# A change to a kernel

A Trainium2 kernel in raw Bass. Each change is traced through the code before it is run; then its result is given, and at the end why.

## The inputs

From the reference program:

~~~python
kernel_name = 'mk_perceiver_d2_seqx_r4_3cf217'
~~~

The reference program's inputs, by name, type and shape:

~~~text
x: float32 [128, 32, 256]
ctx_1024: float32 [128, 257, 256]
mask_BxSxS2_ik1: int32 [128, 32, 257]
L0_xattn_Wq: float32 [256, 256]
L0_xattn_bq: float32 [256]
L0_xattn_Wk: float32 [256, 256]
L0_xattn_bk: float32 [256]
L0_xattn_Wv: float32 [256, 256]
L0_xattn_bv: float32 [256]
L0_xattn_Wo: float32 [256, 256]
L0_xattn_bo: float32 [256]
L0_attn_W_in: float32 [512, 256]
L0_attn_conv_w: float32 [256, 3]
L0_attn_W_x: float32 [96, 256]
L0_attn_W_dt: float32 [256, 64]
L0_attn_b_dt: float32 [256]
L0_attn_A_log: float32 [256, 16]
L0_attn_D_param: float32 [256]
L0_attn_W_C: float32 [256, 16]
L0_attn_W_out: float32 [256, 256]
L0_ffn_w1: float32 [1024, 256]
L0_ffn_b1: float32 [1024]
L0_ffn_w2: float32 [256, 1024]
L0_ffn_b2: float32 [256]
L1_xattn_Wq: float32 [256, 256]
L1_xattn_Wk: float32 [256, 256]
L1_xattn_Wv: float32 [256, 256]
L1_xattn_Wo: float32 [256, 256]
L1_attn_w_qkv: float32 [256, 768]
L1_attn_w_proj: float32 [256, 256]
L1_attn_b_proj: float32 [256]
L1_ffn_switch_w: float32 [256, 8]
L1_ffn_switch_b: float32 [8]
L1_ffn_w1: float32 [8, 256, 1024]
L1_ffn_b1: float32 [8, 1024]
L1_ffn_w2: float32 [8, 1024, 256]
L1_ffn_b2: float32 [8, 256]
~~~

## The kernel

This version passes the check below. Parts that the changes do not touch are left out, as marked.

~~~python
from contextlib import ExitStack
import numpy as np
import concourse.bass as bass
from concourse import mybir
F32 = mybir.dt.float32
F16 = mybir.dt.float16
F8 = mybir.dt.float8e4
BF16 = mybir.dt.bfloat16
I32 = mybir.dt.int32
U32 = mybir.dt.uint32
ALU = mybir.AluOpType
ACT = mybir.ActivationFunctionType
AX = mybir.AxisListType
P = 128
D = 256
NB, T, S2 = 128, 32, 257
TOK = NB * T
NT = TOK // P
H, DH = 16, 16
GB = P // T
C = D // P
EPS = 1e-5
WS = 64.0
PS = 4096.0
BIG = 3.0e38
def wait(eng, sem, value):
    if isinstance(value, int) and value <= 0:
        return
    eng.wait_ge(sem, value)
# ... lines 30 to 32 left out
class Space:
    def __init__(self, nc, ctx, name):
        self.nc, self.ctx, self.name, self.numbers = nc, ctx, name, []
        ctx.callback(self.clear)
    def clear(self):
        if not self.numbers:
            return
        with self.nc.Block() as block:
            @block.sync
            def _(sync):
                first = None
                for n in sorted(self.numbers) + [None]:
                    if first is None:
                        first = last = n
                    elif n is not None and n == last + 1:
                        last = n
                    else:
                        sync.sem_clear(range(first, last + 1))
                        first = last = n
    def sb(self, name, shape, dt):
        return self.ctx.enter_context(self.nc.sbuf_tensor(f"{self.name}_{name}", shape, dt))
    def ps(self, name, shape, dt=F32):
        return self.ctx.enter_context(self.nc.psum_tensor(f"{self.name}_{name}", shape, dt))
    def sem(self, name):
# ... lines 57 to 130 stand in the diff
        ctxp = [(sb(f"ctxh{n}", [P, GB, C, S2], F16), sb(f"ctxl{n}", [P, GB, C, S2], F16)) for n in range(2)]
        mraw = sb("mraw", [P, GB, S2], I32)
        keep = [sb(f"keep{n}", [P, GB, S2], F32) for n in range(2)]
        xn = sb("xn", [P, D], F32)
# ... lines 135 to 163 left out
        SC = 0.25 / (WS * WS)
        PXS = 1.0 if soft else PS
        const_in, bias_ready, px_zeroed = sem("const_in"), sem("bias_ready"), sem("px_zeroed")
        ctx_in = [sem(f"ctx_in{n}") for n in range(2)]
# ... lines 168 to 174 stand in the diff
        k_mm, k_hi, k_lo = sem("k_mm"), sem("k_hi"), sem("k_lo")
        v_mm, v_hi, v_lo = sem("v_mm"), sem("v_hi"), sem("v_lo")
# ... lines 177 to 183 left out
        block = ctx.enter_context(nc.Block())
# ... lines 185 to 203 left out
        def _(sync):
            if soft:
                for t, k in ((bq, "q"), (bk, "k"), (bv, "v")):
                    sync.dma_start(t[:], d[pre + "b" + k]).then_inc(const_in, 16)
                sync.dma_start(bo[:], d[pre + "bo"].rearrange("(a n) -> a n", a=1).to_broadcast([P, D]))\
                    .then_inc(const_in, 16)
            def load(i, gp):
                g = i * 2 + gp
                wait(sync, ctx_split, g - 1)
                sync.dma_start(ctx32[gp][:], d["ctxT"][bass.ds(g, 1)].rearrange("a p j c s -> (a p) j c s"))\
                    .then_inc(ctx_in[gp], 16)
                if soft:
                    wait(sync, mask_used, g)
                    src = d["mask"][bass.ds(g * GB, GB)].rearrange("j q k -> q j k")
                    for h in range(4):
                        sync.dma_start(mraw[32 * h:32 * h + 32], src).then_inc(mask_in, 16)
            def body(i):
                for gp in range(2):
                    load(i, gp)
            run(sync, body)
        @block.gpsimd
        def _(pool):
# ... lines 226 to 230 left out
            def split(i, gp):
                g = i * 2 + gp
                hi, lo = ctxp[gp]
# ... lines 234 to 259 left out
            def norm(i, c):
# ... lines 261 to 279 left out
            def body(i):
                for c in range(8):
                    gp, j = c // 4, c % 4
                    if started(i, c, 1):
                        norm(i, c)
# ... lines 285 to 289 left out
            norm(LASTI, 8)
        @block.tensor
# ... lines 292 to 298 stand in the diff
            def queries(i, gp):
                g = i * 2 + gp
                pe.wait_ge(xn_lo, g + 1)
                for h in range(C):
                    last = mm_split(pe, psA[:, h * P:(h + 1) * P],
                                    [both(W["q"], lambda w: w[:, c, h * P:(h + 1) * P]) for c in range(C)],
                                    [both(xnp, lambda x: x[:, c, :]) for c in range(C)], True, True)
                last.then_inc(q_mm, 1)
            def row257(i, gp):
# ... lines 308 to 314 left out
                mm_split(pe, psA[0:96, :], [both(xk, lambda x: x[:, c, :]) for c in range(C)],
                         [both(W["v"], lambda w: w[:, c, :]) for c in range(C)], True, True).then_inc(vx_mm, 1)
# ... lines 317 to 325 left out
            def transpose257(i, c):
# ... lines 327 to 333 left out
                pe.transpose(psX, px[jp][:], con["ident"][:]).then_inc(pxT_mm, 1)
# ... lines 335 to 366 left out
            def pv257(i, c):
# ... lines 368 to 371 left out
                for j in ((c - 3) % GB, (c - 2) % GB):
                    for half in range(C):
                        at = ((j % 2) * C + half) * P
# ... lines 375 to 472 left out
        def _(act):
# ... lines 474 to 516 left out
            def probs(i, c):
                b, n, j = i * 8 + (c - 1), (c - 1) % 2, (c - 1) % GB
                if soft:
                    act.wait_ge(nm_ready, b + 1)
                    for h in range(4):
                        last = act.activation(prob[n][:, h, :], prob[n][:, h, :], ACT.Exp, bias=nm[n][:, h:h + 1],
                                              scale=SC, accum_out=sm[n][:, h:h + 1])
                    last.then_inc(exp_done, 1)
                else:
# ... lines 526 to 529 left out
                    act.activation(dst, psSx[:, 4 * j:4 * j + 4].unsqueeze(1).to_broadcast([P, 3, 4]), ACT.Sigmoid,
                                   scale=SC)
# ... lines 532 to 573 left out
        def _(dve):
            if soft:
                dve.wait_ge(const_in, 64)
                for t in (bq, bk, bv):
                    dve.tensor_scalar(t[:], t[:], WS, None, ALU.mult).then_inc(bias_ready, 1)
            else:
                for t in (bq, bk, bv):
                    dve.memset(t[:], 0.0).then_inc(bias_ready, 1)
            dve.wait_ge(bias_ready, 3)
# ... lines 583 to 589 stand in the diff
                dve.tensor_tensor(xnp[1][:].rearrange("p c t -> p (c t)"), psA,
                                  xnp[0][:].rearrange("p c t -> p (c t)"), ALU.subtract).then_inc(xn_lo, 1)
            def lo_q(i, gp):
                g = i * 2 + gp
                dve.wait_ge(q_hi, g + 1)
                for h in range(C):
                    last = dve.scalar_tensor_tensor(qp[1][:, h, :], psA[:, h * P:(h + 1) * P], bq[:, h:h + 1],
                                                    qp[0][:, h, :], ALU.add, ALU.subtract)
                last.then_inc(q_lo, 1)
            def lo_257(i, gp):
# ... lines 600 to 604 left out
                dve.tensor_tensor(vx3[32:64, :], psA[32:64, :], vx3[32:64, :], ALU.subtract).then_inc(vx_lo, 1)
                dve.wait_ge(vx_lo, g + 1)
                wait(dve, o_full, (g - 1) * 2)
                dve.tensor_tensor(vxm[gp][:], vx3[:].unsqueeze(1).to_broadcast([96, GB, D]),
                                  con["vmask"][:], ALU.mult).then_inc(vxm_ready, 1)
# ... lines 610 to 613 left out
            def softmax_max(i, c):
# ... lines 615 to 623 left out
                dve.scalar_tensor_tensor(prob[n][:, :, 256],
                                         keep[gp][:, j, 256:257].to_broadcast([P, 4]), NEG,
                                         psSx[:, 4 * j:4 * j + 4], ALU.add, ALU.min).then_inc(s_min, 1)
# ... lines 627 to 668 left out
            def extract(i, c):
# ... lines 670 to 673 left out
                src = psO[:].rearrange("p (n h t) -> p n h t", h=4, t=T)
# ... lines 675 to 748 left out
            extract(LASTI, 9)
# ... lines 750 to 763 stand in the diff
        xn = sb("xn", [P, D], F32)
# ... lines 765 to 767 left out
        psX = ps("psX", [P, 512])
# ... lines 769 to 775 stand in the diff
        block = ctx.enter_context(nc.Block())
        LASTI = NI - 1
        def run(eng, body):
            body(0)
            with eng.Fori(1, LASTI) as i:
# ... lines 781 to 787 left out
        def _(sync):
            sync.dma_start(w2[:], d["L0_ffn_w2"].rearrange("(k p) o -> p k o", p=P)).then_inc(const_in, 16)
            sync.dma_start(b1[:], d["L0_ffn_b1"]).then_inc(const_in, 16)
            sync.dma_start(b2[:], d["L0_ffn_b2"].rearrange("(a n) -> a n", a=1).to_broadcast([P, D])).then_inc(const_in, 16)
        @block.tensor
# ... lines 793 to 799 stand in the diff
                last.then_inc(xnT_mm, 1)
            def hidden(i, c, k):
                gp = c // SPAN
                pe.wait_ge(xn_lo, i * 8 + (gp + 1) * SPAN)
                done = i * 16 + (gp * HC + k)
                wait(pe, h_done, done - 3)
                prods = [p for cc in range(C) for p in split_products(
                    (W1[0][:, cc, k * P:(k + 1) * P], W1[1][:, cc, k * P:(k + 1) * P]),
# ... lines 808 to 835 left out
        def _(act):
            act.wait_ge(const_in, 48)
            def hi_xn(i, c):
                n, gp, t = i * 8 + c, (c // SPAN) % 2, c % SPAN
                act.wait_ge(xnT_mm, n + 1)
                wait(act, h_mm, (i * 2 + c // SPAN - 1) * HC)
                act.activation(xnp[gp][0][:, :, t * P:(t + 1) * P], psX[:, 0:D].rearrange("p (c t) -> p c t", c=C),
                               ACT.Copy).then_inc(xn_hi, 1)
            def relu(i, c, k):
                gp = c // SPAN
                done = i * 16 + (gp * HC + k)
                wait_apart(act, h_mm, done + 1, act_passed)
# ... lines 848 to 861 left out
        def _(dve):
            dve.wait_ge(const_in, 48)
            dve.tensor_copy(w2q[:], w2[:], saturate=False).then_inc(wq_ready, 1)
            dve.tensor_copy(b2q[:], b2[:]).then_inc(wq_ready, 1)
            def lo_xn(i, c):
                n, gp, t = i * 8 + c, (c // SPAN) % 2, c % SPAN
                dve.wait_ge(xn_hi, n + 1)
                dve.tensor_tensor(xnp[gp][1][:, :, t * P:(t + 1) * P], psX[:, 0:D].rearrange("p (c t) -> p c t", c=C),
                                  xnp[gp][0][:, :, t * P:(t + 1) * P], ALU.subtract).then_inc(xn_lo, 1)
# ... lines 871 to 877 stand in the diff
                wait(dve, x_done, n - 1)
                dve.tensor_tensor(y16[c % 2][:], psY[c % 2][:, 0:D], b2q[:], ALU.add).then_inc(y_done, 1)
                dve.wait_ge(y_done, n + 1)
                row = xres[:, bass.ds(n * D, D)]
                dve.tensor_tensor(row, row, y16[c % 2][:], ALU.add).then_inc(x_done, 1)
# ... lines 883 to 892 left out
                        residual(i, c)
# ... lines 894 to 900 stand in the diff
    YS = 1.0 / 32
    with ExitStack() as ctx:
        sp = Space(nc, ctx, "m0")
        sb, ps, sem = sp.sb, sp.ps, sp.sem
        pre = "L0_attn_"
        Win = (sb("winh", [P, C, 2 * D], F16), sb("winl", [P, C, 2 * D], F16))
# ... lines 907 to 913 stand in the diff
        xn = sb("xn", [P, 2, D], F32)
# ... lines 915 to 931 left out
        b_dram = nc.dram_tensor("m0_b", (2, NS * ST), F32, kind="Internal").ap()
# ... lines 933 to 939 stand in the diff
        bp_out, bbc_in = [sem(f"bp_out{n}") for n in range(2)], [sem(f"bbc_in{n}") for n in range(2)]
# ... lines 941 to 946 left out
        block = ctx.enter_context(nc.Block())
# ... lines 948 to 955 left out
        def flat(t):
            return t[:].rearrange("p c t -> p (c t)")
        @block.sync
        def _(sync):
            for t, k in ((conv_w, "conv_w"), (b_dt, "b_dt"), (d_par, "D_param"), (a_log, "A_log")):
                sync.dma_start(t[:], d[pre + k]).then_inc(const_in, 16)
            def spread_b(i, c):
                n, turn = i * U + c, c % 2
                wait_apart(sync, bp_done, n + 1, sync_passed)
                sync.dma_start(b_dram[turn].rearrange("(n t) -> n t", n=NS), bp[turn][R:R + NS, :])\
                    .then_inc(bp_out[turn], 16)
                wait_apart(sync, bp_out[turn], (i * 2 + c // 2 + 1) * 16, sync_passed)
                wait_apart(sync, bx_done, (n - 1) * 2, sync_passed)
                sync.dma_start(Bbc[turn][:].rearrange("p n t -> p (n t)"),
                               b_dram[turn].rearrange("(a n) -> a n", a=1).to_broadcast([P, NS * ST]))\
                    .then_inc(bbc_in[turn], 16)
            def body(i):
                for c in range(U):
                    spread_b(i, c)
            run(sync, body)
        @block.gpsimd
        def _(pool):
            for h in range(C):
                pool.memset(A[h][:], 0.0).then_inc(zeroed, 1)
            def drive(i, c, h):
                n = i * U + c
                pool.wait_ge(bbc_in[c % 2], (i * 2 + c // 2 + 1) * 16)
                pool.wait_ge(u_done, n + 1)
                wait(pool, s_mm, n * 2 + (h - 1))
                pool.tensor_tensor(S[h][:], Bbc[c % 2][:], u[c % U][:, h, :].unsqueeze(1).to_broadcast([P, NS, ST]),
                                   ALU.mult).then_inc(bx_done, 1)
            drive(0, 0, 0)
            def body(i):
                for c in range(U):
                    drive(i, c, 1)
                    if exists(i, c, 1):
                        drive(i + (c + 1) // U, (c + 1) % U, 0)
            run(pool, body)
        @block.tensor
        def _(pe):
            def products(out, lhs, rhs):
                prods = [p for a, b in zip(lhs, rhs) for p in split_products(a, b)]
                for m, (a, b) in enumerate(prods):
                    last = pe.matmul(out, a, b, start=m == 0, stop=m == len(prods) - 1)
                return last
            def part(pair, f):
# ... lines 1002 to 1008 stand in the diff
                        last = pe.transpose(psX[:, k * ST + t * P:k * ST + (t + 1) * P], xn[:, t, k * P:(k + 1) * P],
                                            con["ident"][:])
                last.then_inc(xnT_mm, 1)
# ... lines 1012 to 1035 left out
            def dt_c(i, c):
# ... lines 1037 to 1040 left out
                for rows, out, done in ((slice(0, R), psDt, dt_mm), (slice(R, 96), psCm, c_mm)):
# ... lines 1042 to 1046 left out
                    last.then_inc(done, 1)
# ... lines 1048 to 1173 left out
        def _(dve):
            dve.wait_ge(rate_exp, 1)
            dve.tensor_scalar(rate[:], rate[:], -1.0, None, ALU.mult).then_inc(rate_ready, 1)
            def ln(i, c):
# ... lines 1178 to 1184 stand in the diff
                dve.tensor_tensor(flat(xnp[1]), psX[:], flat(xnp[0]), ALU.subtract).then_inc(xn_lo, 1)
            def conv(i, c):
# ... lines 1187 to 1190 left out
                src = [psC[:, h * ST:(h + 1) * ST].rearrange("p (b t) -> p b t", t=T) for h in range(C)]
                for h in range(C):
                    dve.tensor_scalar(bt[h], src[h], conv_w[:, h, 1:2], None, ALU.mult).then_inc(cv_step, 1)
                for k, (to, fr) in enumerate(((slice(1, T), slice(0, T - 1)), (slice(0, T - 1), slice(1, T)))):
                    for h in range(C):
                        dve.wait_ge(cv_step, n * 6 + (2 * k + h + 1))
                        dve.scalar_tensor_tensor(bt[h][:, :, to], src[h][:, :, fr], conv_w[:, h, 2 * k:2 * k + 1],
                                                 bt[h][:, :, to], ALU.mult, ALU.add).then_inc(cv_step, 1)
            def lo_xs(i, c):
                n = i * U + c
                dve.wait_ge(xs_hi, n + 1)
                dve.tensor_tensor(xsp[1][:], xs[c % U][:], xsp[0][:], ALU.subtract).then_inc(xs_lo, 1)
# ... lines 1203 to 1207 left out
            def dt_u(i, c):
# ... lines 1209 to 1211 left out
                dve.scalar_tensor_tensor(dt[c % U][:], sp_r[:], 1e-5, sp_a[:], ALU.add, ALU.add).then_inc(dt_done, 1)
# ... lines 1213 to 1222 left out
            def read_out(i, c):
# ... lines 1224 to 1237 left out
                dve.scalar_tensor_tensor(yp[1][:], y[:], YS, yp[0][:], ALU.mult, ALU.subtract).then_inc(y_lo, 1)
            def residual(i, c):
# ... lines 1240 to 1243 left out
                dve.scalar_tensor_tensor(o[:], psO[:], 1.0 / (YS * WS), zs[turn][:], ALU.mult, ALU.mult).then_inc(o_done, 1)
                dve.wait_ge(o_done, n + 1)
                row = xres[:, bass.ds(n * (2 * D), 2 * D)]
                dve.tensor_tensor(row, row, o[:], ALU.add).then_inc(x_done, 1)
# ... lines 1248 to 1270 left out
                    if exists(i, c, 3):
                        ln(i + (c + 3) // U, (c + 3) % U)
# ... lines 1273 to 1279 stand in the diff
    with ExitStack() as ctx:
        sp = Space(nc, ctx, "a1")
# ... lines 1282 to 1288 stand in the diff
        xn = sb("xn", [P, 2, D], F32)
        (xnp,) = parts("xn", [P, C, ST], 1)
# ... lines 1291 to 1296 left out
        o = sb("o", [P, C * GB, T], F32)
        (obp,) = parts("ob", [P, C, P], 1)
# ... lines 1299 to 1305 stand in the diff
        s_mm, s_add, s_max, s_sub, exp_done = (sem(k) for k in ("s_mm", "s_add", "s_max", "s_sub", "exp_done"))
        s_sum, r_ready, p_norm, t_mm, pt_hi, pt_lo = (sem(k) for k in ("s_sum", "r_ready", "p_norm", "t_mm", "pt_hi", "pt_lo"))
        pv_mm, o_part, o_ext, ob_hi, ob_lo = (sem(k) for k in ("pv_mm", "o_part", "o_ext", "ob_hi", "ob_lo"))
        y_mm, x_first, x_done = sem("y_mm"), sem("x_first"), sem("x_done")
        block = ctx.enter_context(nc.Block())
# ... lines 1311 to 1318 left out
        def flat(t):
# ... lines 1320 to 1323 left out
        def _(sync):
            sync.dma_start(b_proj[:], d["L1_attn_b_proj"].rearrange("(a n) -> a n", a=1).to_broadcast([P, D]))\
                .then_inc(const_in, 16)
        @block.gpsimd
        def _(pool):
# ... lines 1329 to 1337 left out
            def sub(i, c):
                g = i * 2 * U + c
                pool.wait_ge(s_max, g + 1)
                pool.tensor_tensor(prob[c % 2][:], prob[c % 2][:], mx[c % 2][:].unsqueeze(2).to_broadcast([P, V4 * GB, T]),
                                   ALU.subtract).then_inc(s_sub, 1)
            def norm(i, c):
# ... lines 1344 to 1369 left out
        def _(pe):
            def products(out, lhs, rhs):
                prods = [p for a, b in zip(lhs, rhs) for p in split_products(a, b)]
                for m, (a, b) in enumerate(prods):
                    last = pe.matmul(out, a, b, start=m == 0, stop=m == len(prods) - 1)
                return last
            def part(pair, f):
# ... lines 1377 to 1383 stand in the diff
                        last = pe.transpose(psXV[:, k * ST + t * P:k * ST + (t + 1) * P], xn[:, t, k * P:(k + 1) * P],
                                            con["ident"][:])
                last.then_inc(xnT_mm, 1)
            def qk(i, c, first, psum, taken, ahead, done):
# ... lines 1388 to 1394 left out
                last.then_inc(done, 1)
# ... lines 1396 to 1429 left out
            def attend(i, c):
# ... lines 1431 to 1435 left out
                for v in range(V4):
                    half = slice(v % 2 * 64, v % 2 * 64 + 64)
                    for j in range(GB):
                        at = v // 2 * 512 + j * P
# ... lines 1440 to 1470 left out
        def _(act):
# ... lines 1472 to 1497 left out
            def hi_pT(i, c):
# ... lines 1499 to 1501 left out
                act.activation(flat(pT[0][:]), psT[:], ACT.Copy, scale=PS).then_inc(pt_hi, 1)
            def hi_ob(i, c):
# ... lines 1504 to 1506 left out
                act.activation(flat(obp[0][:]), flat(o[:]), ACT.Copy, scale=1.0 / PS).then_inc(ob_hi, 1)
# ... lines 1508 to 1525 left out
        def _(dve):
            dve.wait_ge(const_in, 16)
            def ln(i, c):
# ... lines 1529 to 1535 stand in the diff
                dve.tensor_tensor(flat(dst[1][:]), psum[:], flat(dst[0][:]), ALU.subtract).then_inc(done, 1)
            def lo_xn(i, c):
                lo(i, c, xn_hi, xnp, psXV, xn_lo)
            def lo_q(i, c):
                lo(i, c, q_hi, qp[c % 2], psQK, q_lo)
            def lo_k(i, c):
                lo(i, c, k_hi, K[c % 2], psQK, k_lo)
# ... lines 1543 to 1560 left out
            def sum_recip(i, c):
                g = i * 2 * U + c
                dve.wait_ge(exp_done, g + 1)
                dve.tensor_reduce(sm[c % 2][:], prob[c % 2][:], AX.X, ALU.add).then_inc(s_sum, 1)
# ... lines 1565 to 1571 left out
            def extract(i, c):
# ... lines 1573 to 1575 left out
                src = psO[:].rearrange("p (n h t) -> p n h t", h=4, t=T)
# ... lines 1577 to 1587 left out
            def residual(i, c):
# ... lines 1589 to 1591 left out
                dve.scalar_tensor_tensor(row, psY[:, 0:D], 1.0 / (WS * WS), row, ALU.mult, ALU.add).then_inc(x_first, 1)
                dve.wait_ge(x_first, g + 1)
                dve.tensor_tensor(row, row, b_proj[:], ALU.add).then_inc(x_done, 1)
# ... lines 1595 to 1600 left out
            def body(i):
                for c in range(2 * U):
# ... lines 1603 to 1616 left out
                    lo_ob(i, c)
                    if c % 2 and exists(i, c // 2, 3, 1):
# ... lines 1619 to 1625 stand in the diff
    PIECE = C * F
    PROB, ID, MEAN, RSTD, ROW = D, D + 1, D + 2, D + 3, D + 4
    assert FC * D == PIECE and SLOTS == 39
    with ExitStack() as ctx:
        sp = Space(nc, ctx, "e1")
        sb = sp.sb
        W = (sb("wh", [P, 2 * E * PIECE], F16), sb("wl", [P, 2 * E * PIECE], F16))
# ... lines 1633 to 1641 stand in the diff
    with ExitStack() as ctx:
        sp = Space(nc, ctx, "e1r")
        sb, ps, sem = sp.sb, sp.ps, sp.sem
        stage = [sb(f"stage{n}", [P, PIECE], F32) for n in range(2)]
        sw, s_bias = sb("sw", [P, C, E], F32), sb("s_bias", [P, E], F32)
        tri, ones, desc, slot, tokid = (sb(k, [P, n], t) for k, n, t in (
            ("tri", P, F32), ("ones", P, F32), ("desc", E, F32), ("slot", SLOTS, F32), ("tokid", NT + 1, I32)))
        consts = {"tri": tri, "ones": ones, "desc": desc, "slot": slot, "tokid": tokid}
        pad = sb("pad", [P, ROW], F32)
        xn = sb("xn", [P, D], F32)
        xnT = [sb(f"xnT{n}", [P, D], F32) for n in range(2)]
        meta = sb("meta", [P, NT, 4], F32)
        lg, ex, oh = sb("lg", [P, NT, E], F32), sb("ex", [P, NT, E], F32), sb("oh", [P, NT, E], F32)
        m1, m2 = sb("m1", [P, NT], F32), sb("m2", [P, NT], F32)
        tot, inc, go_on = sb("tot", [P, E, NT], F32), sb("inc", [P, E, NT], F32), sb("go_on", [P, E, NT], F32)
        cnt, cnt_i, till, off = sb("cnt", [P, E], F32), sb("cnt_i", [P, E], I32), sb("till", [P, E], F32), sb("off", [P, E], F32)
        cmp, own = sb("cmp", [P, SLOTS, E], F32), sb("own", [P, SLOTS], F32)
        place = sb("place", [P, NT], U32)
        row = [sb(f"row{n}", [P, ROW], F32) for n in range(4)]
        idx = [sb(f"idx{n}", [P, 1], U32) for n in range(4)]
        psX, psL, psR = ps("psX", [P, 512]), ps("psL", [P, 512]), ps("psR", [P, 512])
# ... lines 1663 to 1670 stand in the diff
        block = ctx.enter_context(nc.Block())
        LASTI = NPIECE // 2 - 1
        def run(eng, body):
            body(0)
            with eng.Fori(1, LASTI) as i:
# ... lines 1676 to 1678 left out
        def _(sync):
            sync.dma_start(sw[:], d["L1_ffn_switch_w"].rearrange("(c p) e -> p c e", p=P)).then_inc(const_in, 16)
            sync.dma_start(s_bias[:], d["L1_ffn_switch_b"].rearrange("(a n) -> a n", a=1).to_broadcast([P, E]))\
                .then_inc(const_in, 16)
            sync.dma_start(b1[:], d["L1_ffn_b1"]).then_inc(const_in, 16)
            sync.dma_start(b2[:], d["L1_ffn_b2"].rearrange("(a e) n -> a (e n)", a=1).to_broadcast([P, E * D]))\
                .then_inc(const_in, 16)
            for name, tile in consts.items():
                sync.dma_start(tile[:], d["rt_" + name]).then_inc(const_in, 16)
            def body(i):
                for c in range(2):
                    wait_apart(sync, w_lo, i * 2 + (c - 1), passed)
                    sync.dma_start(stage[c][:], d["L1_ffn_w"][bass.ds(i * 2 + c, 1)].rearrange("a p n -> (a p) n"))\
                        .then_inc(w_in[c], 16)
            run(sync, body)
        @block.tensor
        def _(pe):
# ... lines 1696 to 1702 stand in the diff
                last.then_inc(xnT_mm, 1)
            def logits(i, c):
                t = i * 4 + c
                pe.wait_ge(xnT_done, t + 1)
                for k in range(C):
                    last = pe.matmul(psL[:, bass.ds(t * E, E)], xnT[c % 2][:, k * P:(k + 1) * P], sw[:, k, :],
                                     start=k == 0, stop=k == C - 1)
                last.then_inc(l_mm, 1)
            def body(i):
                for c in range(4):
                    transpose(i, c)
                    logits(i, c)
            run(pe, body)
            pe.wait_ge(oh_ready, 1)
            picked = oh[:].rearrange("p t e -> p (t e)")
            pe.matmul(psR[:, 0:NT * E], tri[:], picked, start=True, stop=True)
            pe.matmul(psR[:, NT * E:], ones[:], picked, start=True, stop=True).then_inc(r_mm, 1)
        @block.scalar
        def _(act):
            def hi_w(i, c):
                act.wait_ge(w_in[c], i * 16 + 16)
                act.activation(W[0][:, bass.ds((i * 2 + c) * PIECE, PIECE)], stage[c][:], ACT.Copy, scale=WS).then_inc(w_hi, 1)
            def take(i, c):
                t = i * 4 + c
                act.wait_ge(xnT_mm, t + 1)
                wait(act, l_mm, t - 1)
                act.activation(xnT[c % 2][:], psX[:, 0:D], ACT.Copy).then_inc(xnT_done, 1)
            def body(i):
                for c in range(2):
                    take(i, 2 * c)
                    take(i, 2 * c + 1)
                    hi_w(i, c)
            run(act, body)
            act.wait_ge(step, 3)
            act.activation(ex[:], lg[:], ACT.Exp).then_inc(e_done, 1)
            def copy_x(i, c):
                wait(act, placed[c], i * 16)
                act.activation(row[c][:, 0:D], xres[:, bass.ds((i * 4 + c) * D, D)], ACT.Copy).then_inc(x_copied, 1)
            def body(i):
                for c in range(4):
                    copy_x(i, c)
            run(act, body)
        @block.vector
        def _(dve):
            dve.wait_ge(const_in, 144)
            dve.memset(pad[:, 0:D + 4], 0.0).then_inc(pad_ready, 1)
            dve.wait_ge(pad_ready, 1)
            dve.tensor_copy(pad[:, ID:ID + 1].bitcast(I32), tokid[:, NT:NT + 1]).then_inc(pad_ready, 1)
            dve.memset(go_on[:], 1.0).then_inc(pad_ready, 1)
# ... lines 1752 to 1765 stand in the diff
                at = bass.ds(n * PIECE, PIECE)
                dve.scalar_tensor_tensor(W[1][:, at], stage[c][:], WS, W[0][:, at], ALU.mult, ALU.subtract).then_inc(w_lo, 1)
# ... lines 1768 to 1774 left out
            def did(ins):
                ins.then_inc(step, 1)
                k[0] += 1
                dve.wait_ge(step, k[0])
            def over_e(t):
                return t[:].unsqueeze(2).to_broadcast([P, NT, E])
            dve.wait_ge(l_mm, NT)
# ... lines 1782 to 1830 left out
        def _(pool):
            pool.wait_ge(pad_ready, 2)
            pool.dma_start(rows_dram.rearrange("(s p) f -> p s f", p=P),
                           pad[:].unsqueeze(1).to_broadcast([P, SLOTS, ROW])).then_inc(pad_out, 16)
            pool.wait_ge(pad_out, 16)
            def put(i, c):
                t = i * 4 + c
                wait_apart(pool, x_copied, t + 1, pool_passed)
                wait_apart(pool, meta_copied, t * 2 + 2, pool_passed)
                pool.indirect_dma_start(rows_dram, bass.IndirectOffsetOnAxis(ap=idx[c][:], axis=0), row[c][:], None)\
                    .then_inc(placed[c], 16)
            def body(i):
                for c in range(4):
                    put(i, c)
            run(pool, body)
            for c in range(4):
                pool.wait_ge(placed[c], 16 * NT // 4)
def expert_tiles(nc, con, W, b1, b2, owner, rows_dram, out):
    SLOTS, PIECE, FC, U = owner.shape[1], 2048, 8, 4
    PROB, ID, MEAN, RSTD, ROW = D, D + 1, D + 2, D + 3, D + 4
    with ExitStack() as ctx:
        sp = Space(nc, ctx, "e1t")
        sb, ps, sem = sp.sb, sp.ps, sp.sem
        row = [sb(f"row{n}", [P, ROW], F32) for n in range(U)]
        xn = [sb(f"xn{n}", [P, D], F32) for n in range(2)]
# ... lines 1856 to 1864 left out
        xn_done, xnT_mm, xn_hi, xn_lo = sem("xn_done"), sem("xnT_mm"), sem("xn_hi"), sem("xn_lo")
        h_mm, g_done, hid_hi, hid_lo = sem("h_mm"), sem("g_done"), sem("hid_hi"), sem("hid_lo")
        y_mm, y_taken, o_done = sem("y_mm"), sem("y_taken"), sem("o_done")
        passed, pool_passed, act_passed, pe_passed, dve_passed = (sem(k) for k in (
            "passed", "pool_passed", "act_passed", "pe_passed", "dve_passed"))
        block = ctx.enter_context(nc.Block())
# ... lines 1871 to 1878 left out
        def at(i, c, off):
# ... lines 1880 to 1883 left out
        def _(sync):
            def load(i, c):
                s = i * U + c
                wait_apart(sync, put[c], i * 16, passed)
                sync.dma_start(row[c][:], rows_dram[bass.ds(s * P, P)]).then_inc(row_in[c], 16)
            def body(i):
                for c in range(U):
                    if exists(i, c, 0):
                        load(i, c)
            run(sync, body)
# ... lines 1894 to 1988 left out
        def _(dve):
# ... lines 1990 to 1995 left out
            def lo_xn(i, c):
                s = i * U + c
                dve.wait_ge(xn_hi, s + 1)
                dve.tensor_tensor(xnp[c % 2][1][:].rearrange("p c t -> p (c t)"), psX[:, 0:D],
                                  xnp[c % 2][0][:].rearrange("p c t -> p (c t)"), ALU.subtract).then_inc(xn_lo, 1)
# ... lines 2001 to 2006 left out
            def finish(i, c):
# ... lines 2008 to 2011 left out
                dve.scalar_tensor_tensor(yb[:], psY[c % 2][:, 0:D], 1.0 / WS, b2[:, bass.ds(e * D, D)],
                                         ALU.mult, ALU.add).then_inc(y_taken, 1)
# ... lines 2014 to 2020 left out
            def body(i):
                for c in range(U):
# ... lines 2023 to 2029 left out
                    if exists(i, c, -1):
                        finish(*at(i, c, -1))
            run(dve, body)
def program(nc, d, out, phases):
    with ExitStack() as ctx:
        sp = Space(nc, ctx, "all")
        xres = sp.sb("xres", [P, NT * D], F32)
# ... lines 2037 to 2042 stand in the diff
            def _(sync):
                sync.dma_start(xres[:].rearrange("p (g f) -> p g f", f=D),
                               d["x"].rearrange("(g p) f -> p g f", p=P)).then_inc(x_in, 16)
                for name, tile in con.items():
                    sync.dma_start(tile[:], d["con_" + name]).then_inc(con_in, 16)
# ... lines 2048 to 2054 stand in the diff
            @block.sync
            def _(sync):
                sync.dma_start(out[0:TOK].rearrange("(g p) f -> p g f", p=P),
# ... lines 2058 to 2069 stand in the diff
    p = np.arange(P)
    mask8 = (p[:, None] // DH == np.arange(8)[None, :]).astype(np.float16)
# ... lines 2072 to 2085 left out
def layouts(inputs):
    a = {k: np.asarray(v) for k, v in inputs.items()}
    ctx = a.pop("ctx_1024")
# ... lines 2089 to 2104 left out
    E = w1.shape[0]
# ... lines 2106 to 2121 left out
~~~

## The check

Each version is built for the chip and then run in the instruction-level simulator with its race detector on. The run must end, and the outputs must be finite and agree with the reference within bounds. A version can fail by a data race, a semaphore race, a deadlock, NaN or inf, wrong values, a read of memory that it has not written, or a refusal by the build. The simulator fills memory that was never written with NaN and refuses most reads of bytes that still belong to an earlier tile.

## Change 1, to the kernel above

~~~diff
--- before.py
+++ after.py
@@ -57,74 +57,79 @@
         sem = self.ctx.enter_context(self.nc.semaphore(f"{self.name}_{name}"))
         self.numbers.append(sem.num)
         return sem
-def load_split_weights(nc, name, pairs):
-    with ExitStack() as ctx:
-        sp = Space(nc, ctx, name)
-        width = max(h.shape[1] * h.shape[2] for _, h, _, _ in pairs)
-        stage = [sp.sb(f"stage{n}", [P, width], F32) for n in range(2)]
-        landed = [sp.sem(f"landed{n}") for n in range(2)]
-        hi_done, lo_done = sp.sem("hi_done"), sp.sem("lo_done")
-        block = ctx.enter_context(nc.Block())
-        def view(n):
-            _, h, _, _ = pairs[n]
-            k, c, o = h.shape
-            return stage[n % 2][0:k, 0:c * o].rearrange("p (c o) -> p c o", c=c)
-        @block.sync
-        def _(sync):
-            for n, (w, h, _, _) in enumerate(pairs):
-                wait(sync, lo_done, n - 1)
-                src = w.rearrange("(c p) o -> p c o", p=h.shape[0])
-                sync.dma_start(view(n), src).then_inc(landed[n % 2], 16)
-        @block.scalar
-        def _(act):
-            for n, (_, h, _, scale) in enumerate(pairs):
-                act.wait_ge(landed[n % 2], 16 * (n // 2 + 1))
-                act.activation(h[:], view(n), ACT.Copy, scale=scale).then_inc(hi_done, 1)
-        @block.vector
-        def _(dve):
-            for n, (_, h, lo, scale) in enumerate(pairs):
-                dve.wait_ge(landed[n % 2], 16 * (n // 2 + 1))
-                dve.wait_ge(hi_done, n + 1)
-                dve.scalar_tensor_tensor(lo[:], view(n), scale, h[:], ALU.mult, ALU.subtract).then_inc(lo_done, 1)
 def wait_apart(eng, sem, value, passed):
     if isinstance(value, int) and value <= 0:
         return
     eng.wait_ge(sem, value)
     if not isinstance(value, int):
         eng.sem_inc(passed, 1)
-class LayerNorm:
-    STEPS = 14
+def begin_layer(nc, name, xres, norm, pairs):
+    with ExitStack() as ctx:
+        sp = Space(nc, ctx, name)
+        stage = [sp.sb(f"stage{n}", list(h.shape), F32) for n, (_, h, _, _) in enumerate(pairs)]
+        landed = [sp.sem(f"landed{n}") for n in range(len(pairs))]
+        hi_done, lo_done = sp.sem("hi_done"), sp.sem("lo_done")
+        statistics = Statistics(sp)
+        block = ctx.enter_context(nc.Block())
+        @block.sync
+        def _(sync):
+            for n, (w, h, _, _) in enumerate(pairs):
+                sync.dma_start(stage[n][:], w.rearrange("(c p) o -> p c o", p=h.shape[0])).then_inc(landed[n], 16)
+        @block.scalar
+        def _(act):
+            for n, (_, h, _, scale) in enumerate(pairs):
+                act.wait_ge(landed[n], 16)
+                act.activation(h[:], stage[n][:], ACT.Copy, scale=scale).then_inc(hi_done, 1)
+        @block.vector
+        def _(dve):
+            statistics(dve, xres, norm)
+            for n, (_, h, lo, scale) in enumerate(pairs):
+                dve.wait_ge(landed[n], 16)
+                dve.wait_ge(hi_done, n + 1)
+                dve.scalar_tensor_tensor(lo[:], stage[n][:], scale, h[:], ALU.mult, ALU.subtract).then_inc(lo_done, 1)
+            dve.wait_ge(lo_done, len(pairs))
+class Statistics:
     def __init__(self, sp):
-        self.stats, self.mv, self.passed = sp.sb("ln_stats", [P, 6], F32), sp.sb("ln_mv", [P, 2], F32), sp.sem("ln_passed")
-        self.v, self.y, self.t, self.u = (sp.sb(f"ln_{k}", [P, 1], F32) for k in "vytu")
-        self.step, self.stats_in = sp.sem("ln_step"), sp.sem("ln_stats_in")
-    def __call__(self, dve, n, xrow, out):
+        self.stats, self.mv = sp.sb("ln_stats", [P, NT * 6], F32), sp.sb("ln_mv", [P, NT, 2], F32)
+        self.v, self.t, self.u = (sp.sb(f"ln_{k}", [P, NT], F32) for k in "vtu")
+        self.counted, self.step = sp.sem("ln_counted"), sp.sem("ln_step")
+    def __call__(self, dve, xres, norm):
         k = [0]
         def did(ins):
             ins.then_inc(self.step, 1)
             k[0] += 1
-            dve.wait_ge(self.step, n * self.STEPS + k[0])
-        v, y, t, u = (z[:] for z in (self.v, self.y, self.t, self.u))
-        dve.bn_stats(self.stats[:], xrow).then_inc(self.stats_in, 1)
-        wait_apart(dve, self.stats_in, n + 1, self.passed)
-        did(dve.bn_aggr(self.mv[:], self.stats[:]))
-        did(dve.tensor_scalar(v, self.mv[:, 1:2], EPS, None, ALU.add))
+            dve.wait_ge(self.step, k[0])
+        with dve.Fori(0, NT) as g:
+            dve.bn_stats(self.stats[:, bass.ds(g * 6, 6)], xres[:, bass.ds(g * D, D)]).then_inc(self.counted, 1)
+        dve.wait_ge(self.counted, NT)
+        for g in range(NT - 1):
+            dve.bn_aggr(self.mv[:, g, :], self.stats[:, g * 6:(g + 1) * 6])
+        did(dve.bn_aggr(self.mv[:, NT - 1, :], self.stats[:, (NT - 1) * 6:]))
+        v, y, t, u = self.v[:], norm["rstd"][:], self.t[:], self.u[:]
+        did(dve.tensor_copy(norm["mean"][:], self.mv[:, :, 0]))
+        did(dve.tensor_scalar(v, self.mv[:, :, 1], EPS, None, ALU.add))
         did(dve.tensor_scalar(t.bitcast(I32), v.bitcast(I32), 1, None, ALU.logical_shift_right))
         did(dve.tensor_scalar(y.bitcast(I32), t.bitcast(I32), -1.0, float(0x5f3759df), ALU.mult, ALU.add))
         for _ in range(3):
-            did(dve.scalar_tensor_tensor(t, y, v, y, ALU.mult, ALU.mult))
+            did(dve.tensor_tensor(t, y, y, ALU.mult))
+            did(dve.tensor_tensor(t, t, v, ALU.mult))
             did(dve.tensor_scalar(u, t, -0.5, 1.5, ALU.mult, ALU.add))
             did(dve.tensor_tensor(y, y, u, ALU.mult))
-        did(dve.tensor_scalar(out, xrow, self.mv[:, 0:1], y, ALU.subtract, ALU.mult))
-        assert k[0] == self.STEPS
-def cross_attention(nc, d, xres, con, layer):
+class LayerNorm:
+    def __init__(self, sp, xres, norm):
+        self.xres, self.norm, self.done = xres, norm, sp.sem("xn_done")
+    def __call__(self, dve, g, out):
+        at = bass.ds(g, 1)
+        dve.tensor_scalar(out, self.xres[:, bass.ds(g * D, D)], self.norm["mean"][:, at], self.norm["rstd"][:, at],
+                          ALU.subtract, ALU.mult).then_inc(self.done, 1)
+def cross_attention(nc, d, xres, con, norm, layer):
     soft = layer == 0
     with ExitStack() as ctx:
         sp = Space(nc, ctx, f"x{layer}")
         sb, ps, sem = sp.sb, sp.ps, sp.sem
         pre = f"L{layer}_xattn_"
         W = {k: (sb(f"w{k}h", [P, C, D], F16), sb(f"w{k}l", [P, C, D], F16)) for k in "qkvo"}
-        load_split_weights(nc, f"x{layer}w", [(d[pre + "W" + k], *W[k], WS) for k in "qkvo"])
+        begin_layer(nc, f"x{layer}w", xres, norm, [(d[pre + "W" + k], *W[k], WS) for k in "qkvo"])
         bq, bk, bv = (sb(f"b{k}", [P, C], F32) for k in "qkv")
         bo = sb("bo", [P, D], F32)
         ctx32 = [sb(f"ctx32_{n}", [P, GB, C, S2], F32) for n in range(2)]
@@ -168,7 +173,7 @@
         mask_in, mask_used = sem("mask_in"), sem("mask_used")
         pool_passed = sem("pool_passed")
         ctx_hi, ctx_split, xk_ready = sem("ctx_hi"), sem("ctx_split"), sem("xk_ready")
-        norm_tile = LayerNorm(sp)
+        norm_tile = LayerNorm(sp, xres, norm)
         xnT_mm, xn_hi, xn_lo = sem("xnT_mm"), sem("xn_hi"), sem("xn_lo")
         q_mm, q_hi, q_lo, qbd_ready = sem("q_mm"), sem("q_hi"), sem("q_lo"), sem("qbd_ready")
         vx_mm, vx_hi, vx_lo, vxm_ready = sem("vx_mm"), sem("vx_hi"), sem("vx_lo"), sem("vxm_ready")
@@ -292,7 +297,7 @@
         def _(pe):
             def xnT(i, gp):
                 g = i * 2 + gp
-                pe.wait_ge(norm_tile.step, g * norm_tile.STEPS + norm_tile.STEPS)
+                pe.wait_ge(norm_tile.done, g + 1)
                 for c in range(C):
                     last = pe.transpose(psA[:, c * P:(c + 1) * P], xn[:, c * P:(c + 1) * P], con["ident"][:])
                 last.then_inc(xnT_mm, 1)
@@ -583,7 +588,7 @@
             def ln(i, gp):
                 g = i * 2 + gp
                 wait(dve, xnT_mm, g)
-                norm_tile(dve, g, xres[:, bass.ds(g * D, D)], xn[:])
+                norm_tile(dve, g, xn[:])
             def lo_xn(i, gp):
                 g = i * 2 + gp
                 dve.wait_ge(xn_hi, g + 1)
@@ -750,14 +755,14 @@
             to_ob(LASTI, 1)
             lo_ob(LASTI, 1)
             residual(LASTI, 1)
-def quantized_ffn(nc, d, xres, con):
+def quantized_ffn(nc, d, xres, con, norm):
     SPAN, HC = 4, 8
     NI = NT // 8
     with ExitStack() as ctx:
         sp = Space(nc, ctx, "f0")
         sb, ps, sem = sp.sb, sp.ps, sp.sem
         W1 = (sb("w1h", [P, C, 1024], F16), sb("w1l", [P, C, 1024], F16))
-        load_split_weights(nc, "f0w", [(d["L0_ffn_w1"], *W1, WS)])
+        begin_layer(nc, "f0w", xres, norm, [(d["L0_ffn_w1"], *W1, WS)])
         w2, w2q = sb("w2", [P, HC, D], F32), sb("w2q", [P, HC, D], F8)
         b1 = sb("b1", [P, HC], F32)
         b2, b2q = sb("b2", [P, D], F32), sb("b2q", [P, D], F16)
@@ -769,7 +774,7 @@
         psH = [ps(f"psH{n}", [P, 512]) for n in range(4)]
         psY = [ps(f"psY{n}", [P, 512]) for n in range(2)]
         const_in, wq_ready = sem("const_in"), sem("wq_ready")
-        norm_tile = LayerNorm(sp)
+        norm_tile = LayerNorm(sp, xres, norm)
         xnT_mm, xn_hi, xn_lo = sem("xnT_mm"), sem("xn_hi"), sem("xn_lo")
         act_passed, pe_passed = sem("act_passed"), sem("pe_passed")
         h_mm, h_done, y_mm, y_done, x_done = sem("h_mm"), sem("h_done"), sem("y_mm"), sem("y_done"), sem("x_done")
@@ -793,7 +798,7 @@
         def _(pe):
             def xnT(i, c):
                 n = i * 8 + c
-                pe.wait_ge(norm_tile.step, n * norm_tile.STEPS + norm_tile.STEPS)
+                pe.wait_ge(norm_tile.done, n + 1)
                 wait(pe, xn_lo, n)
                 for k in range(C):
                     last = pe.transpose(psX[:, k * P:(k + 1) * P], xn[:, k * P:(k + 1) * P], con["ident"][:])
@@ -871,7 +876,7 @@
             def ln(i, c):
                 n = i * 8 + c
                 wait(dve, xnT_mm, n)
-                norm_tile(dve, n, xres[:, bass.ds(n * D, D)], xn[:])
+                norm_tile(dve, n, xn[:])
             def residual(i, c):
                 n = i * 8 + (c - SPAN)
                 dve.wait_ge(y_mm, n + 1)
@@ -894,7 +899,7 @@
             run(dve, body)
             for c in range(8, 8 + SPAN):
                 residual(LASTI, c)
-def state_space(nc, d, xres, con):
+def state_space(nc, d, xres, con, norm):
     NS, R = 16, 64
     ST = 2 * P
     NST, U = TOK // ST, 4
@@ -907,7 +912,7 @@
         Wx = (sb("wxh", [P, C, 96], F16), sb("wxl", [P, C, 96], F16))
         WdC = (sb("wdch", [96, 1, D], F16), sb("wdcl", [96, 1, D], F16))
         Wout = (sb("wouth", [P, C, D], F16), sb("woutl", [P, C, D], F16))
-        load_split_weights(nc, "m0w", [(d[pre + "W_in"], *Win, WS), (d[pre + "W_x"], *Wx, WS),
+        begin_layer(nc, "m0w", xres, norm, [(d[pre + "W_in"], *Win, WS), (d[pre + "W_x"], *Wx, WS),
                                        (d[pre + "W_dtC"], *WdC, WS), (d[pre + "W_out"], *Wout, WS)])
         conv_w, b_dt, d_par = sb("conv_w", [P, C, 3], F32), sb("b_dt", [P, C], F32), sb("d_par", [P, C], F32)
         a_log, rate = sb("a_log", [P, C, NS], F32), sb("rate", [P, C, NS], F32)
@@ -933,7 +938,7 @@
         psX, psC, psZ, psPB = ps("psX", [P, 512]), ps("psC", [P, 512]), ps("psZ", [P, 512]), ps("psPB", [P, 512])
         psDt, psCm, psS, psO = ps("psDt", [P, 512]), ps("psCm", [P, 512]), ps("psS", [P, 512]), ps("psO", [P, 512])
         const_in, rate_exp, rate_ready, zeroed = sem("const_in"), sem("rate_exp"), sem("rate_ready"), sem("zeroed")
-        norm_tile = LayerNorm(sp)
+        norm_tile = LayerNorm(sp, xres, norm)
         xnT_mm, xn_hi, xn_lo, xc_mm, z_mm, zs_done = (sem(k) for k in ("xnT_mm", "xn_hi", "xn_lo", "xc_mm", "z_mm", "zs_done"))
         cv_step, xs_done, xs_hi, xs_lo = sem("cv_step"), sem("xs_done"), sem("xs_hi"), sem("xs_lo")
         pb_mm, pb_hi, pb_lo, bp_done = sem("pb_mm"), sem("pb_hi"), sem("pb_lo"), sem("bp_done")
@@ -1002,7 +1007,7 @@
                 return (f(pair[0]), f(pair[1]))
             def xnT(i, c):
                 n = i * U + c
-                pe.wait_ge(norm_tile.step, (n * 2 + 2) * norm_tile.STEPS)
+                pe.wait_ge(norm_tile.done, n * 2 + 2)
                 wait(pe, xn_lo, n)
                 for k in range(C):
                     for t in range(2):
@@ -1178,7 +1183,7 @@
                 n = i * U + c
                 wait(dve, xnT_mm, n)
                 for t in range(2):
-                    norm_tile(dve, n * 2 + t, xres[:, bass.ds(n * (2 * D) + t * D, D)], xn[:, t, :])
+                    norm_tile(dve, n * 2 + t, xn[:, t, :])
             def lo_xn(i, c):
                 n = i * U + c
                 dve.wait_ge(xn_hi, n + 1)
@@ -1273,7 +1278,7 @@
             run(dve, body)
             read_out(LASTI, U)
             residual(LASTI, U)
-def self_attention(nc, d, xres, con):
+def self_attention(nc, d, xres, con, norm):
     ST, NST = 2 * P, NT // 2
     U, V4 = 4, H // 4
     SC = 0.25 / (WS * WS)
@@ -1282,7 +1287,7 @@
         sb, ps, sem = sp.sb, sp.ps, sp.sem
         Wqkv = (sb("wqkvh", [P, C, 3 * D], F16), sb("wqkvl", [P, C, 3 * D], F16))
         Wp = (sb("wph", [P, C, D], F16), sb("wpl", [P, C, D], F16))
-        load_split_weights(nc, "a1w", [(d["L1_attn_w_qkv"], *Wqkv, WS), (d["L1_attn_w_proj"], *Wp, WS)])
+        begin_layer(nc, "a1w", xres, norm, [(d["L1_attn_w_qkv"], *Wqkv, WS), (d["L1_attn_w_proj"], *Wp, WS)])
         b_proj = sb("b_proj", [P, D], F32)
         def parts(name, shape, turns):
             return [(sb(f"{name}h{n}", shape, F16), sb(f"{name}l{n}", shape, F16)) for n in range(turns)]
@@ -1299,7 +1304,7 @@
         psXV, psQK, psT, psY = (ps(k, [P, 512]) for k in ("psXV", "psQK", "psT", "psY"))
         psS, psO = ps("psS", [P, 2, 512]), ps("psO", [P, 1024])
         const_in = sem("const_in")
-        norm_tile = LayerNorm(sp)
+        norm_tile = LayerNorm(sp, xres, norm)
         xnT_mm, xn_hi, xn_lo = sem("xnT_mm"), sem("xn_hi"), sem("xn_lo")
         q_mm, q_hi, q_lo, qbd_ready = (sem(k) for k in ("q_mm", "q_hi", "q_lo", "qbd_ready"))
         k_mm, k_hi, k_lo, v_mm, v_hi, v_lo = (sem(k) for k in ("k_mm", "k_hi", "k_lo", "v_mm", "v_hi", "v_lo"))
@@ -1377,7 +1382,7 @@
                 return (f(pair[0]), f(pair[1]))
             def xnT(i, c):
                 n = i * U + c
-                pe.wait_ge(norm_tile.step, (n * 2 + 2) * norm_tile.STEPS)
+                pe.wait_ge(norm_tile.done, n * 2 + 2)
                 wait(pe, v_lo, n)
                 for k in range(C):
                     for t in range(2):
@@ -1529,7 +1534,7 @@
                 n = i * U + c
                 wait(dve, xnT_mm, n)
                 for t in range(2):
-                    norm_tile(dve, n * 2 + t, xres[:, bass.ds(n * (2 * D) + t * D, D)], xn[:, t, :])
+                    norm_tile(dve, n * 2 + t, xn[:, t, :])
             def lo(i, c, hi_done, dst, psum, done):
                 n = i * U + c
                 dve.wait_ge(hi_done, n + 1)
@@ -1619,7 +1624,7 @@
                         ln(i + (c // 2 + 3) // U, (c // 2 + 3) % U)
             run(dve, body)
             residual(LASTI, 2 * U)
-def experts(nc, d, xres, con, out):
+def experts(nc, d, xres, con, norm, out):
     E, F = 8, 1024
     FC = F // P
     SLOTS = (TOK + E * (P - 1)) // P
@@ -1633,9 +1638,9 @@
         b1, b2 = sb("b1", [P, E * FC], F32), sb("b2", [P, E * D], F32)
         owner = sb("owner", [P, SLOTS], I32)
         rows_dram = nc.dram_tensor("e1_rows", (SLOTS * P, ROW), F32, kind="Internal").ap()
-        sort_tokens(nc, d, xres, con, W, b1, b2, owner, rows_dram)
+        sort_tokens(nc, d, xres, con, norm, W, b1, b2, owner, rows_dram)
         expert_tiles(nc, con, W, b1, b2, owner, rows_dram, out)
-def sort_tokens(nc, d, xres, con, W, b1, b2, owner, rows_dram):
+def sort_tokens(nc, d, xres, con, norm, W, b1, b2, owner, rows_dram):
     E, SLOTS, PIECE = 8, owner.shape[1], 2048
     PROB, ID, MEAN, RSTD, ROW = D, D + 1, D + 2, D + 3, D + 4
     NPIECE = 2 * E
@@ -1663,8 +1668,9 @@
         const_in, pad_ready, pad_out = sem("const_in"), sem("pad_ready"), sem("pad_out")
         w_in = [sem(f"w_in{n}") for n in range(2)]
         w_hi, w_lo = sem("w_hi"), sem("w_lo")
-        norm_tile = LayerNorm(sp)
-        kept, xnT_mm, xnT_done, l_mm = sem("kept"), sem("xnT_mm"), sem("xnT_done"), sem("l_mm")
+        norm_tile = LayerNorm(sp, xres, norm)
+        statistics = Statistics(sp)
+        xnT_mm, xnT_done, l_mm = sem("xnT_mm"), sem("xnT_done"), sem("l_mm")
         step, e_done, oh_ready, r_mm = sem("step"), sem("e_done"), sem("oh_ready"), sem("r_mm")
         passed, pool_passed, x_copied, meta_copied = sem("passed"), sem("pool_passed"), sem("x_copied"), sem("meta_copied")
         placed = [sem(f"placed{n}") for n in range(4)]
@@ -1696,7 +1702,7 @@
             pe.wait_ge(const_in, 144)
             def transpose(i, c):
                 t = i * 4 + c
-                pe.wait_ge(norm_tile.step, t * norm_tile.STEPS + norm_tile.STEPS)
+                pe.wait_ge(norm_tile.done, t + 1)
                 wait(pe, xnT_done, t)
                 for k in range(C):
                     last = pe.transpose(psX[:, k * P:(k + 1) * P], xn[:, k * P:(k + 1) * P], con["ident"][:])
@@ -1752,14 +1758,13 @@
             dve.wait_ge(pad_ready, 3)
             dve.memset(go_on[:, :, 0:1], 0.0).then_inc(pad_ready, 1)
             dve.tensor_copy(meta[:, :, 1].bitcast(I32), tokid[:, 0:NT]).then_inc(pad_ready, 1)
+            statistics(dve, xres, norm)
+            dve.tensor_copy(meta[:, :, 2], norm["mean"][:]).then_inc(pad_ready, 1)
+            dve.tensor_copy(meta[:, :, 3], norm["rstd"][:]).then_inc(pad_ready, 1)
             def ln(i, c):
                 t = i * 4 + c
                 wait(dve, xnT_mm, t)
-                wait_apart(dve, kept, t * 2, passed)
-                norm_tile(dve, t, xres[:, bass.ds(t * D, D)], xn[:])
-                flat = meta[:].rearrange("p t k -> p (t k)")
-                dve.tensor_copy(flat[:, bass.ds(t * 4 + 2, 1)], norm_tile.mv[:, 0:1]).then_inc(kept, 1)
-                dve.tensor_copy(flat[:, bass.ds(t * 4 + 3, 1)], norm_tile.y[:]).then_inc(kept, 1)
+                norm_tile(dve, t, xn[:])
             def lo_w(i, c):
                 n = i * 2 + c
                 dve.wait_ge(w_hi, n + 1)
@@ -2037,6 +2042,7 @@
         con = {"ident": sp.sb("ident", [P, P], F32), "mask8": sp.sb("mask8", [P, 8], F16),
                "mask4h": sp.sb("mask4h", [P, 4], F16), "row4": sp.sb("row4", [P, GB], F32), "phi": sp.sb("phi", [P, T], F32),
                "mask4": sp.sb("mask4", [P, 4], F32), "vmask": sp.sb("vmask", [96, GB, D], F16)}
+        norm = {k: sp.sb(k, [P, NT], F32) for k in ("mean", "rstd")}
         con_in, x_in, x_out = sp.sem("con_in"), sp.sem("x_in"), sp.sem("x_out")
         with nc.Block() as block:
             @block.sync
@@ -2048,7 +2054,7 @@
                 sync.wait_ge(x_in, 16)
                 sync.wait_ge(con_in, 16 * len(con))
         for phase in phases:
-            LAYERS[phase](nc, d, xres, con, out)
+            LAYERS[phase](nc, d, xres, con, norm, out)
         if phases[-1] == "e1":
             return
         with nc.Block() as block:
@@ -2058,12 +2064,12 @@
                                xres[:].rearrange("p (g f) -> p g f", f=D)).then_inc(x_out, 16)
                 sync.wait_ge(x_out, 16)
 LAYERS = {
-    "x0": lambda nc, d, x, con, out: cross_attention(nc, d, x, con, 0),
-    "m0": lambda nc, d, x, con, out: state_space(nc, d, x, con),
-    "f0": lambda nc, d, x, con, out: quantized_ffn(nc, d, x, con),
-    "x1": lambda nc, d, x, con, out: cross_attention(nc, d, x, con, 1),
-    "a1": lambda nc, d, x, con, out: self_attention(nc, d, x, con),
-    "e1": lambda nc, d, x, con, out: experts(nc, d, x, con, out),
+    "x0": lambda nc, d, x, con, norm, out: cross_attention(nc, d, x, con, norm, 0),
+    "m0": lambda nc, d, x, con, norm, out: state_space(nc, d, x, con, norm),
+    "f0": lambda nc, d, x, con, norm, out: quantized_ffn(nc, d, x, con, norm),
+    "x1": lambda nc, d, x, con, norm, out: cross_attention(nc, d, x, con, norm, 1),
+    "a1": lambda nc, d, x, con, norm, out: self_attention(nc, d, x, con, norm),
+    "e1": lambda nc, d, x, con, norm, out: experts(nc, d, x, con, norm, out),
 }
 ORDER = ("x0", "m0", "f0", "x1", "a1", "e1")
 def constants():
~~~

### Trace

1. Hunks in order.
 - `load_split_weights` becomes `begin_layer`: one `stage` and one `landed` per pair, a `Statistics` call, a last wait on `lo_done`.
 - `Statistics`: `ln_stats` [128,192], `ln_mv` [128,32,2], three [128,32] tiles, semaphores `ln_counted`, `ln_step`.
 - `LayerNorm`: one `tensor_scalar` with scalars from `norm["mean"]` and `norm["rstd"]`, semaphore `xn_done`.
 - x0/x1, f0, m0, a1: constructor, PE wait (`done`), `ln` body, `norm` argument.
 - `sort_tokens`: its own `Statistics`, `kept` removed, meta columns 2 and 3 copied in bulk, counted on `pad_ready`.
 - `program`: `norm` tiles [128,32] and the dispatch lambdas.

2. `begin_layer` staging. For m0 the stages are [128,2,512], [128,2,96], [96,1,256] and [128,2,256] F32, that is 4096+768+1024+2048 = 7936 bytes. The source `"(c p) o -> p c o"` with p=96 gives [96,1,256] for WdC, which matches. Each DMA has its own semaphore and `act` and `dve` wait for the full 16. No stage is reused, so the removed `wait(sync, lo_done, n - 1)` protected nothing that still exists. The x layers need 4×2048 = 8192 bytes and f0 needs 8192 against 16384 before; all are freed before the layer's own tiles.

3. Does the loop in `Statistics` cover all tiles? `dve.Fori(0, NT)` has the form of `Fori(1, LASTI)`, so g is 0..31. g=0 reads columns 0:256 and writes stats 0:6; g=15 writes 90:96; g=31 reads 7936:8192 and writes 186:192. Each trip adds 1 to `counted`, and `wait_ge(self.counted, NT)` needs 32. If the end were inclusive, the access would leave `xres`; but `body(0)` followed by a loop to `LASTI`, with tails at LASTI such as `residual(LASTI, 1)`, does not by itself settle that. The sort loop helps: `Fori(1, LASTI)` has LASTI=7 for 32 tiles in groups of 4, and a separate last body is needed only with an exclusive end. That closing call is among omitted lines.

4. The 31 `bn_aggr` instructions before the last carry no increment. Can `tensor_copy(norm["mean"], mv[:, :, 0])` read a stale column? The VectorE queue is strict FIFO (the Trainium skill, PSUM page), and `did` on the 32nd waits for `step` 1. Its completion stands for the earlier ones in the same way as `last.then_inc(q_lo, 1)` does for h=0. The read comes after that wait, in a later instruction, so the pipeline tail of the VectorE DRAIN warning is covered too.

5. Step values: aggr 1, mean 2, v 3, shift 4, magic 5, then 4 per Newton round, 17 in all. Every one is waited for. The chain: t = y·y, t = t·v, u = 1.5 − 0.5t, y = y·u. That is the former `(y*v)*y` in another product order; y² and v are reciprocal in size, so no overflow arises. `y` is `norm["rstd"]`, F32, and bitcast to I32 is the same use as before. In-place outputs coincide exactly with their inputs, not partially. All tiles start at partition 0, so two SBUF inputs share a quadrant.

6. Are the statistics still current when `ln` uses them? They are taken once at the layer's start. In each layer the row of tile n is written only by `residual` for n, which follows `ln` for n because it depends on its result. The last residual of one layer precedes the next `begin_layer` in another `Block`. Row n therefore has the same bytes at both reads.

7. Who writes `norm` before the first read? In x0..a1 it is `begin_layer`, fully waited through `did`, followed by its block's end. In the experts no `begin_layer` runs, but `statistics(dve, xres, norm)` stands before `def ln` is run. The bytes are written on that path as well.

8. PE waits. x0: `done >= g + 1`, one increment per tile: 1, 16, 32. m0 and a1: two `norm_tile` calls per super-tile, wait `n*2+2`: n=0 needs 2, n=7 needs 16, n=15 needs 32. f0 and sort: t=31 needs 32. All are reachable. `xn` is overwritten only after `wait(dve, xnT_mm, n)`; for n=1 this is 1, the first transpose group.

9. The removed `ln` also held 14 vector waits that fenced earlier vector work. Could a neighbour have leaned on them? `lo_xn` waits for `xn_hi`, which needs `xnT_mm`, which needs `done` of this tile; by FIFO completion this still fences vector work before `ln`. What lies between `ln` and that point is partly left out. The printed neighbours carry their own waits: `y_done`, `o_done`, `x_first`, `cv_step`.

10. `kept` and the meta columns. Copies of `mean` and `rstd` follow completed `did` steps. `pad_ready` now ends at 7, not 5. The pool waits for 2, after the tokid copy, and vector increments arrive in order, so later ones harm nothing. Readers of meta are among left-out lines, but vector `did` waits on the sorting `step` come after these copies and fence them. `passed` is still incremented by sync alone, a counter no printed line waits on.

11. Space in the sort, in bytes: `xres` 32768, con 2744, norm 256, W 131072, b1/b2/owner 256+8192+156, giving 175444. Then stages 16384, and the e1r tiles: sw/s_bias 96, consts 1344, pad 1040, xn 1024, xnT 2048, meta 512, lg/ex/oh 3072, m1/m2 256, tot/inc/go_on 3072, cnt group 128, cmp 1248, own 156, place 128, rows 4160, idx 16: 18300. Statistics adds 768+256+384 = 1408. Total 211536. Rounding small tiles to 32 bytes adds about 300, near 211840. Against 224−16 = about 208 KiB, about 1,000 bytes remain. It fits, narrowly. The other layers grow by only about 200 bytes and their totals cannot be formed.

12. Operand legality of the new `tensor_scalar`: input F32 SBUF at a register offset, both scalars [128,1] F32 at register offsets, dtypes equal as two pointer scalars must be. Three dynamic accesses follow one register-valued wait. `lo_w` passes with two dynamic operands after such a wait. The Trainium skill does not say how many register-held addresses an instruction takes, nor forbid a pointer scalar among them. This stays the one open build question.

13. Names: `xn_done` sits in each layer's own Space, and `expert_tiles` has its own under `e1t` without `LayerNorm`. `ln_step` and `step` differ in sort. All lambdas pass `norm`, with `out` last for experts.

14. Weighing: no certain fault. The riskiest new access is the read of `norm["rstd"]` at a dynamic column; the last `did(dve.tensor_tensor(y, y, u, ALU.mult))` closes its ordering. Residual risks are the narrow space in the sort and the dynamic scalars. The forecast is a pass.

Verdict before the run: it passes the check (chance of passing: 80 in 100).

### Result

The version passed the check.

## Why change 1 passed

A near version deadlocked:

~~~text
DeadlockException: Deadlock detected!
simulate(): machine quiescent with 17 timeline(s) still parked — deadlock:
  core 0 I-114: parked on SemWait { wait: SyncWait { sync_type: semaphore, id: 109, ant_name: Some("x0w_ln_counted"), wait_mode: sem_ge_imm, wait_value: Some(32), wait_reg: None }, receive_overhead_ns: 7 }
  core 0 I-196: parked on SemWait { wait: SyncWait { sync_type: semaphore, id: 97, ant_name: Some("barrier_Pool_Activation_PE_DVE_SP_release"), wait_mode: sem_ge_imm, wait_value: Some(1), wait_reg: None }, receive_overhead_ns: 4 }
[cut]
~~~

From that version to this one:

~~~diff
--- before.py
+++ after.py
@@ -100,5 +100,5 @@
             k[0] += 1
             dve.wait_ge(self.step, k[0])
-        with dve.Fori(0, NT - 1) as g:
+        with dve.Fori(0, NT) as g:
             dve.bn_stats(self.stats[:, bass.ds(g * 6, 6)], xres[:, bass.ds(g * D, D)]).then_inc(self.counted, 1)
         dve.wait_ge(self.counted, NT)
~~~

The easiest place to break is the new count in `Statistics`. `with dve.Fori(0, NT) as g:` issues one `bn_stats` per tile, each adding 1 to `counted`, and `dve.wait_ge(self.counted, NT)` asks for 32. The end is exclusive, so g runs 0 to 31 and the sum is exactly 32. No other line increments that semaphore.

The near version looped `Fori(0, NT - 1)`: 31 trips and a sum of 31. Its message shows I-114 parked on `x0w_ln_counted` with wait value 32, in the first layer's `begin_layer`. The other printed timeline is parked on a barrier release, likely because the vector stream never arrives. Had the end been inclusive, 31 as the bound would have given 32 increments and met that wait. The deciding rule is code arithmetic, the exclusive end being shown by the message.

Most of the rest holds by printed lines. The 32nd `bn_aggr` goes through `did`, whose wait precedes the read of `mv`. The last `did(dve.tensor_tensor(y, y, u, ALU.mult))` completes `norm["rstd"]` before any `ln`. Each tile adds one to `done`, so `g + 1` and `n * 2 + 2` are reachable. `statistics(dve, xres, norm)` also runs in `sort_tokens`, where no `begin_layer` does. A chip run is not run.

The trace in hindsight. The forecast was right. Step 3 decided it with 32 trips against a wait of 32, but it inferred the exclusive end partly from a closing call in left-out lines; the near run now settles it. Step 9 is false: "14 vector waits" should be 15, the 14 in `did` plus the one on `stats_in`. Step 10 is false in "still incremented by sync alone": before the change `wait_apart(dve, kept, t * 2, passed)` incremented `passed` too. Step 2 is false in "all are freed before the layer's own tiles": the layer's weight tiles, such as `W` and `Win`, are allocated before `begin_layer` and coexist with the stages; only the tiles after the call come later. Steps 9 and 10 also leaned on left-out vector and meta lines. The pass settles, for build and simulator, the space in the sort and the `tensor_scalar` with register-held scalar columns. In step 4, that one completion covers 31 earlier `bn_aggr` is accepted by the race detector; a chip is not run.

To carry over. When per-tile work moves into a hardware loop followed by a wait on its total, establish whether the loop's end is exclusive and count trips times increments against the awaited value.
